# A change to a kernel

A Trainium2 kernel in raw Bass. Each change is traced through the code before it is run; then its result is given, and at the end why.

## The inputs

From the reference program:

~~~python
kernel_name = 'mk_xattn_ffn_d4_seqx_r8_367e93'
~~~

The reference program's inputs, by name, type and shape:

~~~text
x: float32 [4, 512, 128]
ctx_1024: float32 [4, 77, 128]
mask_BxS2_bf1: bool [4, 77]
mask_Bx1xSxS2_fk1: float32 [4, 1, 512, 77]
mask_BxS2_bk0: bool [4, 77]
L0_xattn_Wq: float32 [128, 128]
L0_xattn_bq: float32 [128]
L0_xattn_Wk: float32 [128, 128]
L0_xattn_bk: float32 [128]
L0_xattn_Wv: float32 [128, 128]
L0_xattn_bv: float32 [128]
L0_xattn_Wo: float32 [128, 128]
L0_xattn_bo: float32 [128]
L0_ffn_Wg: float32 [128, 8]
L0_ffn_gamma: float32 [8, 128]
L0_ffn_beta: float32 [8, 128]
L0_ffn_W1: float32 [8, 128, 512]
L0_ffn_b1: float32 [8, 512]
L0_ffn_W2: float32 [8, 512, 128]
L0_ffn_b2: float32 [8, 128]
L1_xattn_ln_x_g: float32 [128]
L1_xattn_ln_x_b: float32 [128]
L1_xattn_ln_l_g: float32 [128]
L1_xattn_ln_l_b: float32 [128]
L1_xattn_qn_g: float32 [64]
L1_xattn_kn_g: float32 [64]
L1_xattn_Wq: float32 [128, 1024]
L1_xattn_Wkv: float32 [128, 2048]
L1_xattn_Wout: float32 [1024, 128]
L1_xattn_bout: float32 [128]
L1_ffn_router_w: float32 [8, 128]
L1_ffn_actor_w1: float32 [50, 128]
L1_ffn_actor_b1: float32 [50]
L1_ffn_actor_w2: float32 [6, 50]
L1_ffn_actor_b2: float32 [6]
L1_ffn_gate_w: float32 [8, 336, 128]
L1_ffn_up_w: float32 [8, 336, 128]
L1_ffn_down_w: float32 [8, 128, 336]
L2_xattn_wq: float32 [128, 128]
L2_xattn_bq: float32 [128]
L2_xattn_wk: float32 [128, 128]
L2_xattn_bk: float32 [128]
L2_xattn_wv: float32 [128, 128]
L2_xattn_bv: float32 [128]
L2_xattn_wo: float32 [128, 128]
L2_xattn_bo: float32 [128]
L2_ffn_P_w: float32 [64, 128]
L2_ffn_U1: float32 [12, 64]
L2_ffn_U2: float32 [12, 64]
L2_ffn_U3: float32 [12, 64]
L2_ffn_W1: float32 [12, 512, 128]
L2_ffn_W2: float32 [12, 128, 512]
L2_ffn_b2: float32 [12, 128]
L3_xattn_ln_gamma: float32 [128]
L3_xattn_ln_beta: float32 [128]
L3_xattn_Wq: float32 [128, 512]
L3_xattn_Wkv: float32 [128, 1024]
L3_xattn_Wout: float32 [512, 128]
L3_ffn_router_w: float32 [128, 8]
L3_ffn_router_b: float32 [8]
L3_ffn_sw1: float32 [128, 256]
L3_ffn_sb1: float32 [256]
L3_ffn_sw2: float32 [256, 128]
L3_ffn_sb2: float32 [128]
L3_ffn_rw1: float32 [8, 128, 256]
L3_ffn_rb1: float32 [8, 256]
L3_ffn_rw2: float32 [8, 256, 128]
L3_ffn_rb2: float32 [8, 128]
~~~

## The kernel

This version passes the check below. Parts that the changes do not touch are left out, as marked.

~~~python
import math
from collections import namedtuple
from contextlib import ExitStack
import concourse.bass as bass
from concourse import mybir
F32 = mybir.dt.float32
F32R = mybir.dt.float32r
U8 = mybir.dt.uint8
U32 = mybir.dt.uint32
ALU = mybir.AluOpType
ACT = mybir.ActivationFunctionType
AX = mybir.AxisListType
# ... lines 13 to 27 left out
        self.ps = ctx.enter_context(nc.psum_tensor("banks", [P, 8, 512], F32))
# ... lines 29 to 77 left out
def constants(c, norm, fetch):
# ... lines 79 to 83 left out
    with nc.Block() as block:
# ... lines 85 to 117 left out
        def _(act):
# ... lines 119 to 122 left out
            norm.take(act, 0, 1)
            norm.take(act, 1, 2)
# ... lines 125 to 154 left out
class Norm:
    def __init__(self, c, tag, turn, early=3, inner_eps=None, gain=None, shift=None, split=False):
# ... lines 157 to 206 left out
    def turn(self, pe, b, bank):
        pe.wait_ge(self.staged, b + 1)
        for t in range(TPB):
            ins = pe.transpose(self.c.ps[:, bank, t * P:(t + 1) * P], self.stage[:, b % HALVES, t, :], self.c.ident[:])
        ins.then_inc(self.turned, 1)
    def take(self, act, b, bank):
        act.wait_ge(self.turned, b + 1)
        out = self.normT[:, b * SEQ:(b + 1) * SEQ]
        if self.gain is None:
            ins = act.activation(out, self.c.ps[:, bank, :], ACT.Copy)
        else:
            ins = act.activation(out, self.c.ps[:, bank, :], ACT.Identity, bias=self.shift, scale=self.gain)
        ins.then_inc(self.ready, 1)
# ... lines 220 to 231 left out
def cross_attention(c, norm, fetch, nxt, tag, H, D, score_scale, mask):
    nc, ps = c.nc, c.ps
# ... lines 234 to 240 left out
    with ExitStack() as ctx:
# ... lines 242 to 262 left out
        PV, Y, Q = 5, 6, (7, 4)
        if FB == 1:
            K_AT, V_AT, TURN = (0,), Y, 3
# ... lines 266 to 275 left out
        with nc.Block() as block:
# ... lines 277 to 302 left out
            def _(pe):
# ... lines 304 to 331 left out
                def turn(n, i, g):
                    pe.wait_ge(normed, n * 2 + g * 2 // GROUPS + 1)
                    if g >= 2:
                        pe.wait_ge(turn_read, n * GROUPS + g - 1)
                    for a in range(GROUP):
                        h = g * GROUP + a
                        last = pe.transpose(ps[0:KEYS, TURN + g % 2, a * P:(a + 1) * P], prob[:, i, h * KEYS:(h + 1) * KEYS], c.ident[:])
                    last.then_inc(turned, 1)
                def product(n, b, i, g):
                    if g == 0 and i == 0:
                        pe.wait_ge(v_placed, b + 1)
                    pe.wait_ge(turn_read, n * GROUPS + g + 1)
                    for a in range(GROUP):
                        h = g * GROUP + a
                        if FB == 1:
                            last = pe.matmul(ps[a * COLS:(a + 1) * COLS, PV, 0:P], v_now[:, h, :], probT[:, h, :], start=(g == 0), stop=(g == GROUPS - 1))
                        else:
                            last = pe.matmul(ps[h % 2 * D:(h % 2 + 1) * D, PV, h // 2 * P:(h // 2 + 1) * P], v_now[:, h, :], probT[:, h, :], start=True, stop=True)
                    if g == GROUPS - 1:
                        last.then_inc(pv_done, 1)
                def output(n):
                    pe.wait_ge(mixed_ready, n + 1)
                    pe.wait_ge(y_added, n + 1)
                    for j in range(FB):
                        last = pe.matmul(ps[:, Y, 0:P], mixedT[:, j * P:(j + 1) * P], wo[:, j, :], start=(j == 0), stop=(j == FB - 1))
                    last.then_inc(y_done, 1)
                def tile(n, b, i):
                    more = later(n, TPB)
                    project = list(range(FB)) if i == 0 and more else []
# ... lines 361 to 368 left out
                    product(n, b, i, 0)
                    next_queries()
                    for g in range(1, GROUPS):
                        if g + 1 < GROUPS:
                            turn(n, i, g + 1)
                        product(n, b, i, g)
                    if more:
# ... lines 376 to 399 left out
            def _(act):
# ... lines 401 to 442 left out
                norm.take(act, 2, TURN)
                norm.take(act, 3, TURN + 1)
# ... lines 445 to 453 left out
                nxt.norm.take(act, 0, 0)
                nxt.norm.take(act, 1, 1)
            @block.vector
            def _(dve):
# ... lines 458 to 506 left out
                def add(n):
                    dve.wait_ge(y_done, n + 1)
                    x = c.resid[:, bass.ds(n, 1), :].rearrange("p t d -> p (t d)")
                    dve.tensor_tensor(x, ps[:, Y, 0:P], x, ALU.add).then_inc(y_added, 1)
# ... lines 511 to 608 left out
        self.c, self.norm, self.fetch = c, norm, fetch
# ... lines 610 to 625 left out
        c, norm, step = self.c, self.norm, InOrder(dve, self.order)
# ... lines 627 to 636 left out
        c, norm = self.c, self.norm
# ... lines 638 to 716 left out
def experts(c, norm, fetch, nxt, tag, router_kind, kind, R, F):
    nc, ps = c.nc, c.ps
# ... lines 719 to 722 left out
    SLOTS = F if gated else 4
    YBANK = 6 if gated else 4
    func = {"relu": ACT.Relu, "gelu": ACT.Gelu, "swiglu": ACT.Silu}[kind]
    with ExitStack() as ctx:
        route = router_kind(c, ctx, norm, fetch)
        E = route.E
        PAIRS = E // HALVES
# ... lines 730 to 759 left out
        with nc.Block() as block:
# ... lines 761 to 857 left out
            def _(act):
# ... lines 859 to 877 left out
                norm.take(act, 2, 6)
                norm.take(act, 3, 7)
# ... lines 880 to 884 left out
                if nxt is not None:
                    nxt.norm.roots(act, 0, 3)
                    nxt.norm.take(act, 0, 0)
                    nxt.norm.take(act, 1, 1)
# ... lines 889 to 960 left out
def dense_experts(c, norm, fetch, nxt, tag, router_kind, kind, F, lag):
    nc, ps = c.nc, c.ps
# ... lines 963 to 967 left out
    SLOTS, HBANKS, YBANKS, SIDE = lag + 1, 4, (4, 5, 6), 7
    with ExitStack() as ctx:
# ... lines 970 to 987 left out
        def shift_bank(e):
            return YBANKS[1] if e == 0 else SIDE
        def spreads(e):
            return len(range(FIRST + (e - FIRST) % 2, e + 1, 2))
        with nc.Block() as block:
# ... lines 993 to 1037 left out
            def _(pe):
# ... lines 1039 to 1103 left out
                nxt.norm.turn(pe, 0, SIDE)
# ... lines 1105 to 1107 left out
            def _(act):
# ... lines 1109 to 1126 left out
                norm.take(act, 2, 6)
                norm.take(act, 3, 7)
# ... lines 1129 to 1136 left out
                nxt.norm.take(act, 0, SIDE)
                nxt.norm.take(act, 1, YBANKS[(STEPS - 2) % len(YBANKS)])
# ... lines 1139 to 1230 left out
        last.then_inc(self.turned, 1)
    def scalar(self, act, vecs_in):
        act.wait_ge(self.var_ready, 1)
        act.activation(self.work[:, 4, :], self.work[:, 3, :], ACT.Sqrt).then_inc(self.std_ready, 1)
        act.wait_ge(vecs_in, 16)
        act.wait_ge(self.turned, 1)
        act.activation(self.cT[:], self.c.ps[:, 0, 0:BATCH * KEYS], ACT.Identity, bias=self.c.vec("L1_xb"), scale=self.c.vec("L1_xg")).then_inc(self.ready, 1)
    def vector(self, dve, vecs_in):
        step = InOrder(dve, self.order)
        dve.wait_ge(self.ctx_in, 16)
        for b in range(BATCH):
            last = dve.bn_stats(self.stats[:, b, :], self.cx[:, b, :])
        step(last)
        half, gap, spread, var, std, mean = (self.work[:, i, :] for i in range(6))
        dve.tensor_tensor(half, self.stats[:, :, 1], self.stats[:, :, 4], ALU.add)
        dve.tensor_tensor(spread, self.stats[:, :, 2], self.stats[:, :, 5], ALU.add)
        step(dve.tensor_tensor(gap, self.stats[:, :, 1], self.stats[:, :, 4], ALU.subtract))
        dve.tensor_scalar(mean, half, 0.5, None, ALU.mult)
        step(dve.tensor_tensor(gap, gap, gap, ALU.mult))
        step(dve.tensor_scalar(spread, spread, 1.0 / P, NORM_EPS, ALU.mult, ALU.add))
        dve.scalar_tensor_tensor(out=var, in0=gap, scalar=0.25, in1=spread, op0=ALU.mult, op1=ALU.add).then_inc(self.var_ready, 1)
        dve.wait_ge(self.std_ready, 1)
        step(dve.reciprocal(half, std))
        for b in range(BATCH):
            last = dve.tensor_scalar(self.stage[:, b, :], self.cx[:, b, :], mean[:, b:b + 1], half[:, b:b + 1], ALU.subtract, ALU.mult)
        last.then_inc(self.staged, 1)
        dve.memset(self.tiny[:], 1e-30).then_inc(self.prepared, 1)
        dve.scalar_tensor_tensor(out=self.negblock[:], in0=self.c.ident[:, 0:TPB], scalar=-1.0, in1=self.c.ident[:, 64:64 + TPB],
                                 op0=ALU.mult, op1=ALU.subtract).then_inc(self.prepared, 1)
        dve.memset(self.barred[:].bitcast(F32), -1e28).then_inc(self.prepared, 1)
        dve.wait_ge(vecs_in, 16)
        dve.tensor_tensor(self.gains[:], self.c.vec("L1_qg"), self.c.vec("L1_kg"), ALU.mult).then_inc(self.prepared, 1)
        dve.wait_ge(self.keep_in, 32)
        dve.tensor_scalar(self.barredT[:], self.keepT[:], -1.0, 1e30, ALU.add, ALU.mult).then_inc(self.prepared, 1)
        dve.wait_ge(self.prepared, 5)
        dve.tensor_scalar(self.barred[:, :, 0:KEYS], self.keep[:], -1.0, 1e28, ALU.add, ALU.mult)
        dve.tensor_scalar(self.gains[:], self.gains[:], 64 ** -0.5, None, ALU.mult)
        dve.wait_ge(self.ready, 1)
        step(dve.tensor_copy(self.cT_high[:], self.cT[:]))
        step(dve.tensor_tensor(self.cT_low[:], self.cT[:], self.cT_high[:], ALU.subtract))
def latent_attention(c, norm, fetch, nxt, made):
    nc, ps = c.nc, c.ps
    PAIRS, D, CTX = 8, 64, KEYS + 1
    CHUNKS = TPB + 1
    TURNS = PAIRS * BATCH
    KL, Q, NKL, NQL, V4, SUM, Y, MT, KC, NKC, VC = range(11)
    EARLY = [(KC, 0, 4), (VC, 0, 5), (KL, 0, 7), (Q, 0, 6), (NKC, 0, 2), (NKL, 0, 3), (NQL, 0, 4), (KL, 1, 5), (Q, 1, 7),
             (V4, 0, 6), (NKL, 1, 2), (NQL, 1, 3), (MT, 0, 4)]
    SIDES = [(kind, of) for kind, of, _ in EARLY]
    for turn in range(TURNS + 1):
        extra = {0: KC, 1: NKC, 2: VC}.get(turn % BATCH)
        SIDES += [(kind, of) for kind, of, there in (
            (KL, turn + 2, turn + 2 < TURNS), (NKL, turn + 2, turn + 2 < TURNS), (Q, turn + 2, turn + 2 < TURNS), (SUM, turn - 1, turn > 0),
            (NQL, turn + 2, turn + 2 < TURNS), (V4, turn + 1, turn + 1 < TURNS),
            (extra, turn // BATCH + 1, extra is not None and turn // BATCH + 1 < PAIRS and turn < TURNS),
            (MT, turn + 1, turn + 1 < TURNS), (Y, turn - 1, turn > 0)) if there]
    BY_DVE = (KL, Q, Y, MT)
    with ExitStack() as ctx:
        w_first, wv = fetch.tile["first"], fetch.tile["values"]
        w_more, wo = c.sb(ctx, "L1_w_more", [P, PAIRS - 1, 2, P]), c.sb(ctx, "L1_wo", [P, PAIRS, P])
        w_high, w_low = (c.sb(ctx, f"L1_w_{n}", [P, PAIRS, 2, P], F32R) for n in ("high", "low"))
        k_raw, q_raw = c.sb(ctx, "L1_k_raw", [P, 2, SEQ]), c.sb(ctx, "L1_q_raw", [P, SEQ])
        k_sq, q_sq = c.sb(ctx, "L1_k_sq", [P, SEQ]), c.sb(ctx, "L1_q_sq", [P, SEQ])
        k_inv, q_inv, q_hat = (c.sb(ctx, f"L1_{n}", [P, SEQ]) for n in ("k_inv", "q_inv", "q_hat"))
        k_high, k_low, q_high, q_low = (c.sb(ctx, f"L1_{n}", [P, BATCH, SEQ], F32R) for n in ("k_high", "k_low", "q_high", "q_low"))
        kc_raw, kc_sq, kc_inv = (c.sb(ctx, f"L1_kc_{n}", [P, BATCH * KEYS]) for n in ("raw", "sq", "inv"))
        kc_high, kc_low = (c.sb(ctx, f"L1_kc_{n}", [P, 2, BATCH, CTX], F32R) for n in ("high", "low"))
        v, vc = c.sb(ctx, "L1_v", [P, 2, TPB, P]), c.sb(ctx, "L1_vc", [KEYS, 2, BATCH, P])
        top_tok, top_ctx = c.sb(ctx, "L1_top_tok", [P, 2, TPB]), c.sb(ctx, "L1_top_ctx", [P, 2, TPB])
        lead = c.sb(ctx, "L1_lead", [P, 2, SEQ], F32R)
        probT, total = c.sb(ctx, "L1_probT", [P, CHUNKS, 2, SEQ]), c.sb(ctx, "L1_total", [P, 2, 2, SEQ])
        rsum, mixedT = c.sb(ctx, "L1_rsum", [P, SEQ]), c.sb(ctx, "L1_mixedT", [P, SEQ])
        w_in, out_in, w_parted, padded = (c.sem(f"L1_{n}") for n in ("w_in", "out_in", "w_parted", "padded"))
        order, act_order, pool_order, bias_added = (c.sem(f"L1_{n}") for n in ("order", "act_order", "pool_order", "bias_added"))
        side_done, dve_read, act_read = (c.sem(f"L1_{n}") for n in ("side_done", "dve_read", "act_read"))
        k_squared, q_squared, kc_squared = (c.sem(f"L1_{n}") for n in ("k_squared", "q_squared", "kc_squared"))
        k_inv_ready, q_inv_ready, kc_inv_ready = (c.sem(f"L1_{n}") for n in ("k_inv_ready", "q_inv_ready", "kc_inv_ready"))
        k_scaled, kc_scaled, k_ready, q_high_ready, q_ready, kc_ready = (c.sem(f"L1_{n}") for n in (
            "k_scaled", "kc_scaled", "k_ready", "q_high_ready", "q_ready", "kc_ready"))
        bound_done, bound_read, top_ready = (c.sem(f"L1_{n}") for n in ("bound_done", "bound_read", "top_ready"))
# ... lines 1311 to 1324 stand in the diff
        def wait_read(eng, kind, of):
            eng.wait_ge(dve_read if kind in BY_DVE else act_read, reads(kind, of))
        def wait_side(eng, kind, of):
            eng.wait_ge(side_done, at(kind, of) + 1)
        def rows_of(k):
            return P if k < TPB else KEYS
        with nc.Block() as block:
            @block.sync
            def _(sp):
                weights = c.dram["L1_w"].rearrange("j p w f -> p j w f")
                sp.dma_start(w_more[:], weights[:, 1:, 0:2]).then_inc(w_in, 16)
                sp.dma_start(wo[:], c.dram["L1_wo"].rearrange("j p d -> p j d")).then_inc(out_in, 16)
                nxt.fetch.sync(sp)
            @block.gpsimd
            def _(pool):
                step = InOrder(pool, pool_order)
                pool.memset(kc_high[:, :, :, KEYS:CTX].bitcast(F32), 0.0).then_inc(padded, 1)
                def part_weights(p):
                    w = w_first if p == 0 else w_more[:, p - 1]
                    step(pool.tensor_tensor(w_high[:, p], w, bcast(c.one[:], [2, None]).broadcast_to([P, 2, P]), ALU.mult))
                    pool.tensor_tensor(w_low[:, p], w, w_high[:, p], ALU.subtract).then_inc(w_parted, 1)
                def part_keys(turn):
                    pool.wait_ge(k_scaled, turn + 1)
                    high, raw = k_high[:, turn % BATCH, :], k_raw[:, turn % 2, :]
                    step(pool.tensor_tensor(high, raw, c.one[:].broadcast_to([P, SEQ]), ALU.mult))
                    pool.tensor_tensor(k_low[:, turn % BATCH, :], raw, high, ALU.subtract).then_inc(k_ready, 1)
                def part_context(p):
                    pool.wait_ge(kc_scaled, p + 1)
                    high, low = (x[:, p % 2, :, 0:KEYS] for x in (kc_high, kc_low))
                    raw = kc_raw[:].rearrange("p (b k) -> p b k", b=BATCH)
                    step(pool.tensor_tensor(high, raw, bcast(c.one[:], [BATCH, None]).broadcast_to([P, BATCH, KEYS]), ALU.mult))
                    pool.tensor_tensor(low, raw, high, ALU.subtract).then_inc(kc_ready, 1)
                def add(turn, k):
                    pool.wait_ge(exped, turn * CHUNKS + k + 1)
                    rows = slice(0, rows_of(k))
                    for h in range(2):
                        sums = total[:, turn % 2, h]
                        if k == 1:
                            pool.tensor_tensor(sums, probT[:, 0, h], probT[:, 1, h], ALU.add).then_inc(added[h], 1)
                        else:
                            pool.wait_ge(added[h], turn * TPB + k - 1)
                            pool.tensor_tensor(sums[rows], sums[rows], probT[rows, k, h], ALU.add).then_inc(added[h], 1)
                fetch.wait(pool, "first")
                part_weights(0)
                part_context(0)
                part_keys(0)
                pool.wait_ge(w_in, 16)
                part_keys(1)
                part_weights(1)
                for turn in range(TURNS):
                    add(turn, 1)
                    if turn == 0:
                        norm.wait(pool)
                        pool.tensor_tensor(c.resid[:], c.resid[:], bcast(c.row("L1_bout"), [TILES, None]), ALU.add).then_inc(bias_added, 1)
                    if turn % BATCH == 1 and turn // BATCH + 2 < PAIRS:
                        part_weights(turn // BATCH + 2)
                    add(turn, 2)
                    if turn + 2 < TURNS:
                        part_keys(turn + 2)
                    add(turn, 3)
                    if turn % BATCH == 2 and turn // BATCH + 1 < PAIRS:
                        part_context(turn // BATCH + 1)
                    add(turn, 4)
            @block.tensor
            def _(pe):
                def project(out, p, kind, tokens):
                    return split_product(pe, out, (w_high[:, p, kind, :], w_low[:, p, kind, :]), tokens)
                def halves(out, ones_of, moving):
                    for h in range(2):
                        last = pe.matmul(out[HEAD[h]], ones_of(h), moving(h), start=True, stop=True)
                    return last
# ... lines 1396 to 1402 stand in the diff
                        if 2 <= of < BATCH:
                            norm.wait_parts(pe, of)
                        if b == 0 and p > 0:
                            pe.wait_ge(w_parted, p + 1)
                        last = project(out, p, 1, norm.parts(b * SEQ, (b + 1) * SEQ))
                    elif kind == Q:
                        last = project(out, p, 0, norm.parts(b * SEQ, (b + 1) * SEQ))
                    elif kind == NKL:
                        pe.wait_ge(k_squared, of + 1)
                        last = halves(out, lambda h: c.pairsum[:, HEAD[h]], lambda h: k_sq[:])
                    elif kind == NQL:
                        pe.wait_ge(q_squared, of + 1)
                        last = halves(out, lambda h: c.pairsum[:, HEAD[h]], lambda h: q_sq[:])
                    elif kind == V4:
                        for k in range(TPB):
                            for h in range(2):
                                t = b * SEQ + k * P + h * D
                                last = pe.matmul(out[HEAD[h], k * P:(k + 1) * P], c.normT[:, t:t + D], wv[:, p, :], start=True, stop=True)
                    elif kind == SUM:
                        for h in range(2):
                            pe.wait_ge(added[h], of * TPB + TPB)
                        last = halves(out, lambda h: made.all_one[:], lambda h: total[:, of % 2, h, :])
                    elif kind == Y:
                        pe.wait_ge(mixed_ready, of + 1)
                        for t in range(TPB):
                            for h in range(2):
                                last = pe.matmul(out[HEAD[h], t * P:(t + 1) * P], mixedT[:, t * P + h * D:t * P + h * D + D], wo[:, p, :], start=True, stop=True)
                    elif kind == MT:
                        pe.wait_ge(top_ready, of + 1)
                        last = pe.transpose(out[:, 0:P], made.top_wide[:], c.ident[:])
                    elif kind == KC:
                        pe.wait_ge(w_parted, of + 1)
                        last = project(out[:, 0:BATCH * KEYS], of, 1, (made.cT_high[:], made.cT_low[:]))
                    elif kind == NKC:
                        pe.wait_ge(kc_squared, of + 1)
                        last = halves(out[:, 0:BATCH * KEYS], lambda h: c.pairsum[:, HEAD[h]], lambda h: kc_sq[:])
                    else:
                        for a in range(BATCH):
                            last = pe.matmul(out[0:KEYS, a * P:(a + 1) * P], made.cT[:, a * KEYS:(a + 1) * KEYS], wv[:, of, :], start=True, stop=True)
                    last.then_inc(side_done, 1)
                def bound(turn, k, banks=4):
                    p, b = turn // BATCH, turn % BATCH
# ... lines 1445 to 1450 stand in the diff
                        for h in range(2):
                            last = pe.matmul(ps[:, banks + h, :], q_high[HEAD[h], b, k * P:(k + 1) * P], k_high[HEAD[h], b, :], start=True, stop=True)
                    else:
                        pe.wait_ge(kc_ready, p + 1)
                        for h in range(2):
                            pe.matmul(ps[:, banks + h, 0:TPB * CTX].rearrange("p (t k) -> p t k", t=TPB), made.ones[HEAD[h], :],
                                      bcast(made.barred[HEAD[h], b, :], [TPB, None]), start=True, stop=False)
                        for t in range(TPB):
                            for h in range(2):
                                last = pe.matmul(ps[:, banks + h, t * CTX:(t + 1) * CTX], q_high[HEAD[h], b, t * P:(t + 1) * P], kc_high[HEAD[h], p % 2, b, :],
                                                 start=False, stop=t == TPB - 1)
                    last.then_inc(bound_done, 1)
                def scores(turn, k):
                    n, p, b = turn * CHUNKS + k, turn // BATCH, turn % BATCH
                    slot, rows = n % 2 * 2, rows_of(k)
                    if n >= 2:
                        pe.wait_ge(exped, n - 1)
                    if k < TPB:
                        high, low = (x[:, b, k * P:(k + 1) * P] for x in (k_high, k_low))
                    else:
                        high, low = (x[:, p % 2, b, 0:KEYS] for x in (kc_high, kc_low))
                    to = [ps[0:rows, slot + h, :] for h in range(2)]
                    for h in range(2):
                        pe.matmul(to[h], low[HEAD[h]], q_high[HEAD[h], b, :], start=True, stop=False)
                    if k == 0:
                        pe.wait_ge(q_ready, turn + 1)
                    for h in range(2):
                        pe.matmul(to[h], high[HEAD[h]], q_low[HEAD[h], b, :], start=False, stop=False)
                    for h in range(2):
                        pe.matmul(to[h], high[HEAD[h]], q_high[HEAD[h], b, :], start=False, stop=False)
                    if k == 0:
                        wait_read(pe, MT, turn)
                    for h in range(2):
                        last = pe.matmul(to[h], made.ones[HEAD[h], 0:rows], lead[HEAD[h], turn % 2, :], start=False, stop=True)
                    last.then_inc(scored, 1)
                def product(turn, k):
                    p, b = turn // BATCH, turn % BATCH
                    pe.wait_ge(exped, turn * CHUNKS + k + 1)
                    if k == 0 and turn > 0:
                        pe.wait_ge(mixed_ready, turn)
                    for h in range(2):
                        if k < TPB:
                            last = pe.matmul(O[HEAD[h]], v[:, turn % 2, k, HEAD[h]], probT[:, k, h, :], start=(k == 0), stop=False)
                        else:
                            last = pe.matmul(O[HEAD[h]], vc[:, p % 2, b, HEAD[h]], probT[0:KEYS, k, h, :], start=False, stop=True)
                    last.then_inc(pv_done, 1)
                use_side(KC, 0)
                fetch.wait(pe, "values")
                use_side(VC, 0)
                norm.wait_parts(pe, 0)
                use_side(KL, 0)
                use_side(Q, 0)
                use_side(NKC, 0)
                use_side(NKL, 0)
                wait_read(pe, KC, 0)
                use_side(NQL, 0)
                norm.wait_parts(pe, 1)
                wait_read(pe, VC, 0)
                use_side(KL, 1)
                wait_read(pe, KL, 0)
                use_side(Q, 1)
                norm.turn(pe, 2, 0)
                norm.turn(pe, 3, 1)
                wait_read(pe, Q, 0)
                use_side(V4, 0)
                wait_read(pe, NKC, 0)
                use_side(NKL, 1)
                wait_read(pe, NKL, 0)
                use_side(NQL, 1)
                wait_read(pe, NQL, 0)
                wait_read(pe, KL, 1)
                pe.wait_ge(padded, 1)
                bound(0, 0)
                norm.wait(pe)
                pe.wait_ge(out_in, 16)
                bound(0, 1, 0)
                bound(0, 2)
                pe.wait_ge(bound_read, 2)
                bound(0, 3, 0)
                bound(0, 4)
                wait_read(pe, Q, 1)
                use_side(MT, 0)
                wait_read(pe, V4, 0)
                wait_read(pe, NQL, 1)
                pe.wait_ge(bound_read, 4)
                for turn in range(TURNS):
                    more, much = turn + 1 < TURNS, turn + 2 < TURNS
                    p, b = turn // BATCH, turn % BATCH
                    scores(turn, 0)
                    if much:
                        use_side(KL, turn + 2)
                    if more:
                        bound(turn + 1, 0)
                    if turn > 0:
                        product(turn - 1, 2)
                    scores(turn, 1)
                    if more:
                        bound(turn + 1, 1)
                    if much:
                        use_side(NKL, turn + 2)
                    if turn > 0:
                        product(turn - 1, 3)
                    if much:
                        use_side(Q, turn + 2)
                    scores(turn, 2)
                    if more:
                        bound(turn + 1, 2)
                    if turn > 0:
                        use_side(SUM, turn - 1)
                        product(turn - 1, 4)
                    if much:
                        use_side(NQL, turn + 2)
                    if more:
                        bound(turn + 1, 3)
# ... lines 1565 to 1585 stand in the diff
            def _(act):
                norm.roots(act, norm.early, BATCH)
                act.preload_act_table_set("natural_log_exp_and_others")
                step = InOrder(act, act_order)
                def square_keys(turn):
                    wait_read(act, KL, turn)
                    act.activation(k_sq[:], k_raw[:, turn % 2, :], ACT.Square).then_inc(k_squared, 1)
                def square_queries(turn):
                    wait_side(act, Q, turn)
                    act.activation(q_sq[:], side(Q, turn), ACT.Square).then_inc(q_squared, 1)
                def take_context(p):
                    wait_side(act, KC, p)
                    if p > 0:
                        act.wait_ge(kc_ready, p)
                    act.activation(kc_raw[:], side(KC, p)[:, 0:BATCH * KEYS], ACT.Copy).then_inc(act_read, 1)
                    wait_read(act, KC, p)
                    act.activation(kc_sq[:], kc_raw[:], ACT.Square).then_inc(kc_squared, 1)
                def invert(kind, of, inv, ready):
                    wait_side(act, kind, of)
                    act.activation(inv[:], side(kind, of)[:, 0:inv.shape[1]], ACT.Ln, scale=1.0 / D, bias=made.tiny[:]).then_inc(act_read, 1)
                    wait_read(act, kind, of)
                    act.activation(inv[:], inv[:], ACT.Exp, scale=-0.5).then_inc(ready, 1)
                def invert_keys(turn):
                    if turn > 0:
                        act.wait_ge(k_scaled, turn)
                    invert(NKL, turn, k_inv, k_inv_ready)
                def invert_queries(turn):
                    if turn > 0:
                        act.wait_ge(q_ready, turn)
                    invert(NQL, turn, q_inv, q_inv_ready)
                def invert_sum(turn):
                    wait_side(act, SUM, turn)
                    act.activation(rsum[:], side(SUM, turn), ACT.Ln).then_inc(act_read, 1)
                    wait_read(act, SUM, turn)
                    act.activation(rsum[:], rsum[:], ACT.Exp, scale=-1.0).then_inc(rsum_ready, 1)
                def take_v(turn):
                    wait_side(act, V4, turn)
                    act.activation(v[:, turn % 2].rearrange("p k f -> p (k f)"), side(V4, turn), ACT.Copy).then_inc(act_read, 1)
                def take_vc(p):
                    wait_side(act, VC, p)
                    act.activation(vc[:, p % 2].rearrange("p b f -> p (b f)"), side(VC, p)[0:KEYS], ACT.Copy).then_inc(act_read, 1)
                def exps(turn, k):
                    n = turn * CHUNKS + k
                    slot, rows = n % 2 * 2, slice(0, rows_of(k))
                    act.wait_ge(scored, n + 1)
                    if turn > 0:
                        act.wait_ge(pv_done, n - CHUNKS + 1)
                        act.wait_ge(added[1], (turn - 1) * TPB + max(k, 1))
                    if k < TPB:
                        act.activation(probT[:, k], ps[:, slot:slot + 2, :], ACT.Exp).then_inc(exped, 1)
                    else:
                        act.activation(probT[rows, k], ps[rows, slot:slot + 2, :], ACT.Exp, bias=made.barredT[:, turn % BATCH:turn % BATCH + 1]).then_inc(exped, 1)
                take_context(0)
                take_vc(0)
                square_keys(0)
                square_queries(0)
                invert(NKC, 0, kc_inv, kc_inv_ready)
                invert_keys(0)
                invert_queries(0)
                square_keys(1)
                square_queries(1)
                norm.take(act, 2, 0)
                norm.take(act, 3, 1)
                take_v(0)
                invert_keys(1)
                invert_queries(1)
                for turn in range(TURNS):
                    more, much = turn + 1 < TURNS, turn + 2 < TURNS
                    p, b = turn // BATCH, turn % BATCH
                    exps(turn, 0)
                    if much:
                        square_keys(turn + 2)
                    exps(turn, 1)
                    if much:
                        invert_keys(turn + 2)
                        square_queries(turn + 2)
                    exps(turn, 2)
                    if turn > 0:
                        invert_sum(turn - 1)
                    if much:
                        invert_queries(turn + 2)
                    exps(turn, 3)
                    if more:
                        take_v(turn + 1)
                    if p + 1 < PAIRS:
                        if b == 0:
                            take_context(p + 1)
                        if b == 1:
                            invert(NKC, p + 1, kc_inv, kc_inv_ready)
                        if b == 2:
                            take_vc(p + 1)
                    exps(turn, 4)
# ... lines 1678 to 1685 stand in the diff
                def read_bound(turn, k, banks=4):
                    dve.wait_ge(bound_done, turn * CHUNKS + k + 1)
                    if k < TPB:
                        dve.tensor_reduce(top_tok[:, :, k:k + 1].rearrange("p h k -> p (h k)"), ps[:, banks:banks + 2, :], AX.X, ALU.max).then_inc(bound_read, 1)
                    else:
                        dve.tensor_reduce(top_ctx[:], ps[:, banks:banks + 2, 0:TPB * CTX].rearrange("p h (t k) -> p h t k", t=TPB), AX.X, ALU.max).then_inc(bound_read, 1)
                        dve.wait_ge(bound_read, turn * CHUNKS + CHUNKS)
                        dve.tensor_tensor(made.top_wide[:].rearrange("p (h t) -> p h t", h=2)[:, :, 0:TPB], top_tok[:], top_ctx[:], ALU.max).then_inc(top_ready, 1)
                def take_lead(turn):
                    wait_side(dve, MT, turn)
                    dve.tensor_tensor(lead[:, turn % 2, :].rearrange("p (t q) -> p t q", t=TPB), bcast(side(MT, turn)[:, 0:P], [TPB, None]),
                                      bcast(made.negblock[:], [None, P]), ALU.mult).then_inc(dve_read, 1)
                def take_keys(turn):
                    wait_side(dve, KL, turn)
                    dve.tensor_copy(k_raw[:, turn % 2, :], side(KL, turn)).then_inc(dve_read, 1)
                def take_queries(turn):
                    wait_side(dve, Q, turn)
                    dve.wait_ge(q_squared, turn + 1)
                    dve.tensor_scalar(q_raw[:], side(Q, turn), made.gains[:], None, ALU.mult).then_inc(dve_read, 1)
                def scale_keys(turn):
                    dve.wait_ge(k_inv_ready, turn + 1)
                    x = k_raw[:, turn % 2, :]
                    dve.scalar_tensor_tensor(out=x, in0=k_inv[:], scalar=1e8, in1=x, op0=ALU.min, op1=ALU.mult).then_inc(k_scaled, 1)
                def scale_context(p):
                    dve.wait_ge(kc_inv_ready, p + 1)
                    dve.scalar_tensor_tensor(out=kc_raw[:], in0=kc_inv[:], scalar=1e8, in1=kc_raw[:], op0=ALU.min, op1=ALU.mult).then_inc(kc_scaled, 1)
                def high_queries(turn):
                    wait_read(dve, Q, turn)
                    dve.wait_ge(q_inv_ready, turn + 1)
                    step(dve.scalar_tensor_tensor(out=q_hat[:], in0=q_inv[:], scalar=1e8, in1=q_raw[:], op0=ALU.min, op1=ALU.mult))
                    dve.tensor_copy(q_high[:, turn % BATCH, :], q_hat[:]).then_inc(q_high_ready, 1)
                def low_queries(turn):
                    b = turn % BATCH
                    dve.wait_ge(q_high_ready, turn + 1)
                    dve.tensor_tensor(q_low[:, b, :], q_hat[:], q_high[:, b, :], ALU.subtract).then_inc(q_ready, 1)
                def mix(turn):
                    dve.wait_ge(rsum_ready, turn + 1)
                    dve.wait_ge(pv_done, turn * CHUNKS + CHUNKS)
                    dve.tensor_tensor(mixedT[:], O, rsum[:], ALU.mult).then_inc(mixed_ready, 1)
                def add_result(turn):
                    wait_side(dve, Y, turn)
                    b = turn % BATCH
                    x = c.resid[:, b * TPB:(b + 1) * TPB, :]
                    dve.tensor_tensor(x, side(Y, turn).rearrange("p (t d) -> p t d", t=TPB), x, ALU.add).then_inc(dve_read, 1)
                norm.part(dve, 0)
                norm.moments(dve, norm.early, BATCH)
                norm.part(dve, 1)
                take_keys(0)
                take_queries(0)
                norm.scales(dve, norm.early, BATCH)
                scale_context(0)
                scale_keys(0)
                take_keys(1)
                norm.normalise(dve, 2)
                norm.normalise(dve, 3)
                high_queries(0)
                low_queries(0)
                take_queries(1)
                scale_keys(1)
                read_bound(0, 0)
                read_bound(0, 1, 0)
                read_bound(0, 2)
                read_bound(0, 3, 0)
                read_bound(0, 4)
                take_lead(0)
                high_queries(1)
                low_queries(1)
                norm.part(dve, 2)
                for turn in range(TURNS):
                    more, much = turn + 1 < TURNS, turn + 2 < TURNS
                    if much:
                        take_keys(turn + 2)
                    if more:
                        read_bound(turn + 1, 0)
                        read_bound(turn + 1, 1)
                    if much:
                        take_queries(turn + 2)
                    if more:
                        read_bound(turn + 1, 2)
                    if turn > 0:
# ... lines 1766 to 1768 left out
                    if more:
# ... lines 1770 to 1775 left out
                    if more:
# ... lines 1777 to 1785 left out
                    if turn == TURNS - 2:
                        wait_read(dve, Y, turn - 1)
# ... lines 1788 to 1791 left out
                mix(TURNS - 1)
                add_result(TURNS - 1)
                wait_read(dve, Y, TURNS - 1)
def mixture_addressed(c, norm, fetch, nxt):
    nc, ps, tag = c.nc, c.ps, "L2f"
# ... lines 1797 to 1801 left out
    with ExitStack() as ctx:
# ... lines 1803 to 1828 left out
        SIDE = 6
        def turned_block(n):
            return ps[:, TURN + n % 2, :].rearrange("p (f t) -> p f t", f=FB)
        with nc.Block() as block:
# ... lines 1833 to 1880 left out
            def _(pe):
# ... lines 1882 to 1896 left out
                def turn(n):
                    pe.wait_ge(gelu_ready, n + 1)
                    if n >= 2:
                        pe.wait_ge(turn_read, n - 1)
                    for f in range(FB):
                        last = pe.transpose(ps[:, TURN + n % 2, f * P:(f + 1) * P], hid[:, n, f * P:(f + 1) * P], c.ident[:])
                    last.then_inc(turned, 1)
# ... lines 1904 to 1910 left out
                for n in range(TILES):
                    if n in turn_weights:
# ... lines 1913 to 1915 left out
                        for t in range(TPB):
                            last = pe.transpose(ps[0:L, SIDE + b % 2, t * P:(t + 1) * P], weight[:, 2, b * TPB + t, :], c.ident[:])
# ... lines 1918 to 1920 left out
                for n in range(TILES):
                    if n in multiply_biases:
# ... lines 1923 to 1926 left out
                        for t in range(TPB):
                            last = pe.matmul(ps[:, SIDE + b % 2, t * P:(t + 1) * P], weightT[:, (b * TPB + t) * P:(b * TPB + t + 1) * P], b2[:], start=True, stop=True)
# ... lines 1929 to 1948 left out
            def _(act):
                norm.roots(act, norm.early, BATCH)
                for b in range(BATCH):
                    if b == 2:
                        norm.take(act, 2, 6)
                        norm.take(act, 3, 7)
# ... lines 1955 to 1959 left out
                for b in range(BATCH):
                    act.wait_ge(wT_done, b + 1)
                    act.activation(weightT[:, b * SEQ:(b + 1) * SEQ], ps[0:L, SIDE + b % 2, :], ACT.Copy).then_inc(wT_ready, 1)
# ... lines 1963 to 1973 left out
                nxt.norm.take(act, 0, TURN)
                nxt.norm.take(act, 1, TURN + 1)
            @block.vector
            def _(dve):
# ... lines 1978 to 2043 left out
                for n in range(TILES):
                    if n in multiply_biases:
# ... lines 2046 to 2048 left out
                        dve.tensor_tensor(x, ps[:, SIDE + b % 2, :].rearrange("p (t d) -> p t d", t=TPB), x, ALU.add).then_inc(b2_added, 1)
# ... lines 2050 to 2135 left out
def laid_out(i):
# ... lines 2137 to 2152 left out
    packed = lambda w, b, *more: np.concatenate([w, b.reshape(len(b), -1, P).transpose(0, 2, 1), *(m[:, :, None] for m in more)], 2)
# ... lines 2154 to 2192 left out
~~~

## The check

Each version is built for the chip and then run in the instruction-level simulator with its race detector on. The run must end, and the outputs must be finite and agree with the reference within bounds. A version can fail by a data race, a semaphore race, a deadlock, NaN or inf, wrong values, a read of memory that it has not written, or a refusal by the build. The simulator fills memory that was never written with NaN and refuses most reads of bytes that still belong to an earlier tile.

## Change 1, to the kernel above

~~~diff
--- before.py
+++ after.py
@@ -1311,14 +1311,14 @@
         scored, exped, pv_done, rsum_ready, mixed_ready = (c.sem(f"L1_{n}") for n in ("scored", "exped", "pv_done", "rsum_ready", "mixed_ready"))
         added = c.pair("L1_added")
         HEAD = [slice(0, D), slice(D, 2 * D)]
-        O, SIDE, TOPS = ps[:, 6, :], 7, 4
+        O, SIDE, IN_BOUNDS = ps[:, 6, :], 7, {MT: 4, Y: 5}
         def at(kind, of):
             return SIDES.index((kind, of))
         def side(kind, of):
             n = at(kind, of)
-            return ps[:, TOPS if kind == MT else EARLY[n][2] if n < len(EARLY) else SIDE, :]
+            return ps[:, IN_BOUNDS[kind] if kind in IN_BOUNDS else EARLY[n][2] if n < len(EARLY) else SIDE, :]
         def last_beside(n):
-            return next(x for x in reversed(SIDES[:n]) if x[0] != MT)
+            return next(x for x in reversed(SIDES[:n]) if x[0] not in IN_BOUNDS)
         def reads(kind, of):
             n = at(kind, of)
             return sum((k in BY_DVE) == (kind in BY_DVE) for k, _ in SIDES[:n + 1])
@@ -1396,7 +1396,7 @@
                 def use_side(kind, of):
                     out = side(kind, of)
                     n = at(kind, of)
-                    if n >= len(EARLY) and kind != MT:
+                    if n >= len(EARLY) and kind not in IN_BOUNDS:
                         wait_read(pe, *last_beside(n))
                     p, b = of // BATCH, of % BATCH
                     if kind == KL:
@@ -1445,6 +1445,8 @@
                     if k == 0:
                         pe.wait_ge(k_ready, turn + 1)
                         pe.wait_ge(q_high_ready, turn + 1)
+                        if turn >= 2:
+                            wait_read(pe, Y, turn - 2)
                     if banks == 4 and turn + k > 0:
                         pe.wait_ge(bound_read, turn * CHUNKS + k - (turn == 0))
                     if k < TPB:
@@ -1565,21 +1567,21 @@
                     scores(turn, 3)
                     if more:
                         use_side(V4, turn + 1)
-                        bound(turn + 1, 4)
                     product(turn, 0)
                     if p + 1 < PAIRS and b < BATCH - 1:
                         use_side((KC, NKC, VC)[b], p + 1)
+                    if more:
+                        bound(turn + 1, 4)
                     scores(turn, 4)
+                    product(turn, 1)
                     if more:
                         use_side(MT, turn + 1)
-                    product(turn, 1)
                     if turn > 0:
                         use_side(Y, turn - 1)
                 for k in (2, 3, 4):
                     product(TURNS - 1, k)
-                pe.wait_ge(bound_read, TURNS * CHUNKS)
-                nxt.norm.turn(pe, 0, 4)
-                nxt.norm.turn(pe, 1, 5)
+                nxt.norm.turn(pe, 0, 0)
+                nxt.norm.turn(pe, 1, 1)
                 use_side(SUM, TURNS - 1)
                 use_side(Y, TURNS - 1)
             @block.scalar
@@ -1678,8 +1680,8 @@
                 nxt.norm.roots(act, 0, 2)
                 act.preload_act_table_set("natural_log_exp_and_others")
                 invert_sum(TURNS - 1)
-                nxt.norm.take(act, 0, 4)
-                nxt.norm.take(act, 1, 5)
+                nxt.norm.take(act, 0, 0)
+                nxt.norm.take(act, 1, 1)
             @block.vector
             def _(dve):
                 step = InOrder(dve, order)
~~~

### Trace

1. The diff, hunk by hunk.
 - Names: `TOPS` becomes `IN_BOUNDS = {MT: 4, Y: 5}`. `side` puts Y in bank 5 instead of bank 7, and `last_beside` skips Y as well as MT.
 - `use_side`: the `wait_read(pe, *last_beside(n))` is now skipped for Y too.
 - `bound`: at `k == 0` with `turn >= 2` a new `wait_read(pe, Y, turn - 2)` on `dve_read`.
 - PE loop: `bound(turn + 1, 4)` moves behind `product(turn, 0)` and the KC/NKC/VC side; `product(turn, 1)` moves before MT. The tail loses `pe.wait_ge(bound_read, TURNS * CHUNKS)`, and `nxt.norm.turn` uses banks 0 and 1.
 - ScalarE tail: `nxt.norm.take` reads banks 0 and 1.

2. Banks of Y against the bounds. `bound` with `banks=4` writes `ps[:, 4 + h, :]`, banks 4 and 5. Does Y(turn-1) land in bank 5 while `tensor_reduce` still reads it? Trip 5: `bound(6, 4)`, then `scores(5, 4)`, `product(5, 1)`, `use_side(MT, 6)`, `use_side(Y, 4)`. MT does `pe.wait_ge(top_ready, of + 1)`, that is 7. `top_ready` is raised behind `dve.wait_ge(bound_read, turn * CHUNKS + CHUNKS)`, so all bound reads of turn 6 are over. Y stands behind that wait on the same PE queue. In trip TURNS-1 no MT is issued, but no bound follows the one already cleared by MT(TURNS-1). This direction closes on `top_ready`.

3. The opposite direction: the next `bound` must not overwrite Y before `add_result` has read it. The new line is meant for this. Which Y does it name? `bound` is called as `bound(turn + 1, 0)` near the start of trip `turn`. Inside, its parameter is turn+1, so it waits for the read of Y(turn+1-2) = Y(turn-1). The PE issues Y(turn-1) in `if turn > 0: use_side(Y, turn - 1)` at the end of trip `turn`. The suspicion is that the wait precedes its own producer.

4. Count the threshold, because `dve_read` is shared by KL, Q, Y and MT and might be met by other increments. `reads(Y, 0)` counts `BY_DVE` entries of `SIDES` up to Y(0).
 - EARLY holds KL0, Q0, KL1, Q1, MT0: 5.
 - The list for trip 0 holds KL2, Q2 and MT1, since SUM and Y need `turn > 0`: 8.
 - The list for trip 1 holds KL3, Q3, MT2, Y0: 12.
 So `wait_read(pe, Y, 0)` is `dve_read >= 12`.

5. Run the PE. Prologue: `bound(0, k)` for k 0 to 4 has turn 0, so no new wait. Trip 0: `scores(0, 0)`, KL2, `bound(1, 0)` with parameter 1, no new wait. The later items include `bound(1, 1)`, NKL2, Q2, `bound(1, 2)`, NQL2, `bound(1, 3)`, V4(1), `product(0, 0)`, KC(1), `bound(1, 4)`, `scores(0, 4)`, `product(0, 1)`, MT(1). No Y is issued in trip 0.
 Trip 1: `scores(1, 0)`, `use_side(KL, 3)`, then `bound(2, 0)`. Its parameter is 2, so `if turn >= 2` holds and the PE waits for `dve_read >= 12`.

6. What can `dve_read` reach there? The PE has issued KL0, Q0, KL1, Q1, MT0, KL2, Q2, MT1 and KL3 among the sides read by the DVE. These give at most 9. Q3 is issued after `product(0, 3)`, behind `bound(2, 0)`. MT2 and Y0 come at the end of trip 1. Each read begins with `wait_side(dve, kind, of)`, which needs `side_done` from the PE. `take_queries(3)` therefore cannot run, nor can `take_lead(2)` or `add_result(0)`. The value stays at 9 or below, against 12.

7. Can a left-out DVE line break this? The printed `dve_read` increments sit in `take_lead`, `take_keys`, `take_queries` and `add_result`, each behind a `wait_side` on a side that the blocked PE has not issued. `side_done` is raised only by `use_side`. The left-out lines of the DVE loop stand between calls of those helpers, and the threshold comes from `SIDES`, in which Y(0) follows three entries still missing. The PE loop itself is printed in full, and its only `use_side(Y, turn - 1)` is the last item of the trip. An in-order sequencer does not pass a wait to reach a later matmul: the Trainium skill's page on TensorE states that matmuls start and complete in program order and that only weight loads are pulled ahead.

8. Does the hang get preceded by a race in trips 0 or 1? `bound(1, 4)` still waits `bound_read` >= 9 for bank 4 and 5 reuse: 1 * 5 + 4 = 9, the reads of `bound(0, 0..4)` and `bound(1, 0..3)`. `bound(1, 0)` waits for 5. MT(0) in bank 4 is read before `scores(0, 0)` finishes, by `wait_read(pe, MT, 0)` at k == 0, and `bound(1, 0)` comes after it. The side in bank 7 keeps its order: KL3 waits for the last entry outside `IN_BOUNDS`, KC(1), by `act_read`. The moved `product(0, 1)` writes bank 6 in the same accumulation order, behind `product(0, 0)`. Nothing breaks before the stop.

9. Tail, briefly. Banks 0 to 3 carry the last scores: n = 159 (k = 4) has slot 2, n = 158 has slot 0. `product(TURNS - 1, 3)` and `product(TURNS - 1, 4)` wait for `exped` 159 and 160, so the exps reading banks 0 and 1 are over before `nxt.norm.turn(pe, 0, 0)`. The ScalarE takes name the same banks, 0 and 1. The removed `bound_read` wait guarded banks 4 and 5, which `nxt.norm.turn` no longer uses there. This part closes, though it is not reached.

10. Weighing. The bank sharing is sound in one direction, the tail is consistent, and the moved bound keeps its waits. The new wait in `bound(2, 0)` asks for the DVE's read of Y(0), which the same PE queue issues about one trip later, and the count cannot be filled otherwise (9 against 12). That holds on every schedule. ScalarE and the DVE then stop on `scored`, `bound_done` or `side_done`. The forecast is a hang in trip 1 of the latent attention.

Verdict before the run: it deadlocks (chance of passing: 2 in 100).

### Result

The version deadlocked.

~~~text
DeadlockException: Deadlock detected!
simulate(): machine quiescent with 11 timeline(s) still parked — deadlock:
  Core 0: DVE waits for PE, PE waits for DVE.
  The program has branches, so an instruction said to be still to come may never run.
  Core 0: DVE is stuck at I-10246 (TensorReduce, kernel.py:1691): L1_bound_done (Sem211) is 10 and must be >= 11. PE I-4642 (Matmult, kernel.py:1454) would add 1, but comes 2 instructions after I-4640, where PE is stuck; 149 more instructions would add to it.
  Core 0: PE is stuck at I-4640 (EventSemaphore, just before kernel.py:1454): L1_dve_read (Sem197) is 9 and must be >= 12. DVE I-10251 (TensorScalarPtr, kernel.py:1706) would add 1, but comes 3 instructions after I-10246, where DVE is stuck; 118 more instructions would add to it.
  Core 0: PL is stuck at I-3693 (TensorTensor, kernel.py:1363): L1_exped (Sem215) is 6 and must be >= 7. ACT I-8833 (Activation, kernel.py:1637) would add 1, but comes 1 instruction after I-8832, where ACT is stuck; 153
~~~

## Trying a fix

Steps 3 to 6 found it. The PE's wait for `L1_dve_read` >= 12 (it is 9) is the added `wait_read(pe, Y, turn - 2)` in `bound(2, 0)`; DVE's wait for `L1_bound_done` >= 11 needs that bound. The repair must name the Y issued before the bound: `turn - 3`, from turn 3.

~~~diff
--- before.py
+++ after.py
@@ -1446,6 +1446,6 @@
                         pe.wait_ge(k_ready, turn + 1)
                         pe.wait_ge(q_high_ready, turn + 1)
-                        if turn >= 2:
-                            wait_read(pe, Y, turn - 2)
+                        if turn >= 3:
+                            wait_read(pe, Y, turn - 3)
                     if banks == 4 and turn + k > 0:
                         pe.wait_ge(bound_read, turn * CHUNKS + k - (turn == 0))
~~~

`bound(3, 0)` in trip 2 now waits for Y(0), issued at the end of trip 1, and later trips keep that distance, so bank 5 stays guarded. The last two Y products follow `mixed_ready`, raised after the earlier `add_result` on the DVE queue. The risk is a left-out DVE line: `bound(turn + 1, 4)` now follows `product(turn, 0)`, which needs `mix(turn - 1)`; reading that bound before the mix would deadlock. That order is likely right, so a pass is expected. Chance of passing: 88 in 100.

The patched version passed the check.

The patched version passed, on the simulator and not on a chip. The wait now names an earlier Y, so the patch cures the hang, keeps a guard on bank 5 and gives up no part of the change. The forecast guessed at the DVE's left-out lines; the pass rules out the deadlock it feared there, though it does not show those lines. The claim that the earlier `add_result` stands before the `mix` that raises `mixed_ready` rests on them too. The moved bound and the new tail passed only together with the rest.

## Why change 1 failed

Where one in-order queue both issues a product and waits for the read of it, it must issue the product before that wait. Here no other increments can fill the count. `bound(turn + 1, 0)` is called in trip `turn`, where the last Y already issued is Y(turn-2). Before the change Y lay in bank 7, and `wait_read(pe, *last_beside(n))` ordered it there. The rule comes from the code and the message. A chip would hang too: the Trainium skill's page on debugging hangs lists an unsatisfiable set of semaphore waits as a cause.

The trace in hindsight. The forecast was right, by the true cause. Steps 3 to 6 decided it, and their 12 and 9 match the message. Step 7 is false where it says Y(0) "follows three entries still missing": of the entries that the DVE reads it follows two, Q3 and MT2, and is itself the third missing one. Step 7 also met the left-out lines of the DVE loop; the message settles that doubt, since the DVE is parked on `L1_bound_done` with the PE parked behind `L1_dve_read`. The closings of steps 2, 8 and 9 agree with the pass of the patched version, which keeps that code.

To carry over. When a wait is added inside a helper that a software-pipelined loop calls with a shifted index, substitute the caller's argument; if the waiting in-order queue itself issues the awaited product, check that it does so before the wait.
